# A change to a kernel

A Trainium2 kernel in raw Bass. Each change is traced through the code before it is run; then its result is given, and at the end why.

## The inputs

The reference program's inputs, by name, type and shape:

~~~text
x: float32 [32, 112, 256]
ctx_1024: float32 [32, 375, 256]
L0_attn_Wq: float32 [256, 256]
L0_attn_bq: float32 [256]
L0_attn_Wk: float32 [256, 256]
L0_attn_bk: float32 [256]
L0_attn_Wv: float32 [256, 256]
L0_attn_bv: float32 [256]
L0_attn_Wo: float32 [256, 256]
L0_attn_bo: float32 [256]
L0_xattn_Wq: float32 [256, 256]
L0_xattn_bq: float32 [256]
L0_xattn_Wk: float32 [256, 256]
L0_xattn_bk: float32 [256]
L0_xattn_Wv: float32 [256, 256]
L0_xattn_bv: float32 [256]
L0_xattn_Wo: float32 [256, 256]
L0_xattn_bo: float32 [256]
L0_ffn_w_gate: float32 [768, 256]
L0_ffn_w_up: float32 [768, 256]
L0_ffn_w_down: float32 [256, 768]
~~~

## The kernel

This version passes the check below. Parts that the changes do not touch are left out, as marked.

~~~python
from contextlib import ExitStack
import numpy as np
import concourse.bass as bass
from concourse import mybir
F32 = mybir.dt.float32
F32R = mybir.dt.float32r
BF16 = mybir.dt.bfloat16
I16 = mybir.dt.int16
U16 = mybir.dt.uint16
ALU = mybir.AluOpType
ACT = mybir.ActivationFunctionType
AX = mybir.AxisListType
B, L, S, D = 32, 112, 375, 256
H, HD = 16, 16
P = 128
KT = D // P
OCT, QUAD = 8, 4
NC = 3
C = S // NC
SP = S + 1
NU = KT * NC
QW = QUAD * L
HALF_ROWS = QUAD * HD
BANK = 512
SCALE = HD ** -0.5
EPS = 1e-5
F = 768
FT = F // P
GT = 4 * L
NG = B * L // GT
QBLK = 32
QMAX = 2.0 ** 15 - 1.0
WMAX = 2.0 ** 3 - 1.0
TINY = 1e-12
SIGQ = 65536.0
LOW = 15
HIGH = -16
STAGES = 7
FIRST = 1 - STAGES
LOOP_FROM = 2
LOOP_PAIRS = (B - STAGES - LOOP_FROM) // 2
LOOP_TO = LOOP_FROM + 2 * LOOP_PAIRS
WORK_USES = (
# ... lines 44 to 48 left out
SLOT_USES = (
# ... lines 50 to 52 left out
WORK_OF = {use: bank for bank, uses in enumerate(WORK_USES) for use, _ in uses}
SLOT_OF = {unit: slot for slot, uses in enumerate(SLOT_USES) for unit, _ in uses}
def before(uses, use, batch):
    place = [u for u, _ in uses].index(use)
    i = batch - uses[place][1]
    while i >= FIRST:
        for name, stage in reversed(uses[:place]):
            if 0 <= i + stage < B:
                yield name, i + stage
        place, i = len(uses), i - 1
class Batch:
    def __init__(self, pair, off):
        self.pair, self.off = pair, off
        self.par = off % 2
        self.looped = not isinstance(pair, int)
    def plus(self, d):
        return Batch(self.pair, self.off + d)
    def back(self, d):
        return Batch(self.pair, self.off - d)
    def exists(self):
        return self.looped or 0 <= self.off < B
# ... lines 74 to 80 left out
        return sum(1 for _ in before(WORK_USES[WORK_OF[use]], use, self.off))
# ... lines 82 to 86 left out
        last = sum(1 for _ in before(uses, use, self.off + 2 * (LOOP_PAIRS - 1)))
# ... lines 88 to 92 left out
def wait(eng, sem, value):
    if isinstance(value, int) and value <= 0:
        return
    eng.wait_ge(sem, value)
def decoder(nc, a, out, x2_dram):
    with ExitStack() as persist:
        def keep(name, shape, dt=F32):
            return persist.enter_context(nc.sbuf_tensor(name, shape, dt))
        ident = keep("ident", [P, P])
        x2T_all = keep("x2T_all", [P, KT, B * L])
        xmax_all = keep("xmax_all", [P, B])
        wT = {n: [keep(f"{n}T_{p}", [P, KT, F], F32R) for p in ("hi", "lo")] for n in ("w_up", "w_gate")}
        w_down = keep("w_down", [P, KT, F])
# ... lines 106 to 110 left out
class AttentionConstants:
    def __init__(self, ctx, nc, a, x2T_all):
        def sb(name, shape, dt=F32):
            return ctx.enter_context(nc.sbuf_tensor(name, shape, dt))
        self.a = a
        self.const_ld = ctx.enter_context(nc.semaphore("const_ld"))
        self.cleared = ctx.enter_context(nc.semaphore("alibi_cleared"))
# ... lines 118 to 134 left out
        N_CONST = len(names) + len(columns) + len(rows) + 7
# ... lines 136 to 152 left out
        for dst, src in ((self.mask8, "mask8"), (self.even_odd, "even_odd"), (self.sel_raw, "sel")):
# ... lines 154 to 164 left out
def quantise_weights(nc, a, ident, wT, w_down, constants):
    NB = KT * F // QBLK
    with ExitStack() as ctx:
        def sb(name, shape, dt=F32):
            return ctx.enter_context(nc.sbuf_tensor(name, shape, dt))
        def sem(name):
            return ctx.enter_context(nc.semaphore(name))
# ... lines 172 to 176 left out
        scale = {n: sb(f"scale_{n}", [P, NB]) for n in order}
        inverse = {n: sb(f"inverse_{n}", [P, NB]) for n in order}
        bank = [ctx.enter_context(nc.psum_tensor(f"wbank{p}", [P, BANK], F32)) for p in range(2)]
        HALF = F // 2
        N_FILLS = 2 * KT
        loaded = {n: sem(f"loaded_{n}") for n in order}
        ident_ld, step_done, value_done = sem("ident_ld"), sem("step_done"), sem("value_done")
        turned, hi_done, lo_done = sem("turned"), sem("hi_done"), sem("lo_done")
        block = ctx.enter_context(nc.Block())
        @block.sync
        def _(sp):
            for n in load_order:
                sp.dma_start(raw[n][:].rearrange("p (t b) e -> p t (b e)", t=a[n].shape[0] // P),
                             a[n].rearrange("(t p) i -> p t i", p=P)).then_inc(loaded[n], 16)
            sp.dma_start(ident[:], a["ident"]).then_inc(ident_ld, 16)
            constants.load_weights(sp, constants.names)
# ... lines 193 to 223 left out
        def _(pool):
            constants.clear_alibi(pool)
        @block.scalar
        def _(act):
            constants.load_columns(act)
            constants.load_rows(act)
            constants.load_alibi(act)
            for f in range(2 * N_FILLS):
                n, k, h = order[f // N_FILLS], (f // 2) % KT, f % 2
                act.wait_ge(turned, f + 1)
                act.activation(wT[n][0][:, k, h * HALF:(h + 1) * HALF], bank[f % 2][:, 0:HALF], ACT.Copy)\
                    .then_inc(hi_done, 1)
        @block.tensor
        def _(pe):
            pe.wait_ge(ident_ld, 16)
            for f in range(2 * N_FILLS):
                e, k, h = f // N_FILLS, (f // 2) % KT, f % 2
                pe.wait_ge(value_done, (1, 3)[e])
                if f >= 2:
                    pe.wait_ge(lo_done, f - 1)
                rows = value[order[e]][:].rearrange("p (t b) e -> p t (b e)", t=FT)
                for j in range(FT // 2):
                    ins = pe.transpose(bank[f % 2][:, j * P:(j + 1) * P],
                                       rows[:, h * (FT // 2) + j, k * P:(k + 1) * P], ident[:])
                ins.then_inc(turned, 1)
def attention(nc, a, ident, x2T_all, xmax_all, x2_dram, constants):
    with ExitStack() as ctx:
        def sb(name, shape, dt=F32):
            return ctx.enter_context(nc.sbuf_tensor(name, shape, dt))
        def sem(name):
            return ctx.enter_context(nc.semaphore(name))
# ... lines 255 to 257 left out
        half = sb("half", [P, 1])
# ... lines 259 to 300 left out
        score = [ctx.enter_context(nc.psum_tensor(f"score{p}", [P, 2, BANK], F32)) for p in range(2)]
        work = [ctx.enter_context(nc.psum_tensor(f"work{p}", [P, BANK], F32)) for p in range(2)]
        outX = ctx.enter_context(nc.psum_tensor("outX", [P, KT, 2 * L], F32))
        maxT = ctx.enter_context(nc.psum_tensor("maxT", [P, BANK], F32))
# ... lines 305 to 346 left out
        block = ctx.enter_context(nc.Block())
# ... lines 348 to 362 left out
            def step(n0, n1, n2, n3, n4, n5, n6):
                if n5:
                    load_x(n5)
                    load_ctx(n5)
                if n0:
                    save_x2(n0)
# ... lines 369 to 409 left out
            def step(n0, n1, n2, n3, n4, n5, n6):
                if n5:
                    add_output_bias(n5)
                if n4:
                    diagonal_queries(n4, 0)
                if n2:
                    inverse_root(n2, 1)
                if n6:
                    diagonal_keys(n6, 0)
                    diagonal_keys(n6, 1)
                if n4:
                    diagonal_queries(n4, 1)
                if n5:
                    inverse_root(n5, 0)
                    add_output_bias_2(n5)
# ... lines 425 to 687 left out
            def largest(n):
                dve.wait_ge(x2_done, n.times(1, 1))
                dve.tensor_reduce(xmax_all[0:L, bass.ds(n.times(1), 1)], x2[:], AX.X, ALU.max,
                                  apply_absolute_value=True).then_inc(xmax_done, 1)
# ... lines 692 to 1024 left out
def feed_forward(nc, out, x2_dram, ident, x2T_all, xmax_all, wT, w_down):
    with ExitStack() as keep:
        def sb(name, shape, dt=F32):
            return keep.enter_context(nc.sbuf_tensor(name, shape, dt))
        U = sb("U", [P, NG, FT, GT])
        up_q = sb("up_q", [P, NG, FT, GT], I16)
        tiny = {n: sb(n, [P, 1]) for n in (
            "x_scale", "x_inv", "up_scale", "up_inv", "gate_scale", "gate_inv",
            "glu_unit", "glu_scale", "glu_inv", "h_unit", "h_scale", "h_inv")}
        ones = sb("ones", [P, P])
        wd = [t[:].rearrange("p k n -> p (k n)").rearrange("p (m n) -> p m n", m=FT) for t in wT["w_gate"]]
        with ExitStack() as parts:
            xh = [[parts.enter_context(nc.sbuf_tensor(f"xq{q}_{p}", [P, KT, GT], F32R)) for p in ("hi", "lo")]
                  for q in range(2)]
            gate_product(nc, x2T_all, xmax_all, wT["w_gate"], ident, ones, U, xh, tiny)
            gated(nc, x2T_all, wT["w_up"], w_down, wd, ident, ones, U, up_q, xh, tiny)
            hidden_values(nc, x2T_all, wT["w_up"], w_down, ident, ones, U, up_q, xh, tiny)
        down(nc, out, x2_dram, x2T_all, wT["w_up"], wd, U, up_q, tiny)
class GlobalMax:
    def __init__(self, ctx, nc, name, ones, ident, bank):
        self.ones, self.ident, self.bank = ones, ident, bank
        self.diag = ctx.enter_context(nc.sbuf_tensor(f"{name}_diag", [P, P], F32))
        self.col = ctx.enter_context(nc.sbuf_tensor(f"{name}_col", [P, 1], F32))
        self.top = ctx.enter_context(nc.sbuf_tensor(f"{name}_top", [P, 1], F32))
        self.col_done = ctx.enter_context(nc.semaphore(f"{name}_col_done"))
        self.diag_done = ctx.enter_context(nc.semaphore(f"{name}_diag_done"))
        self.spread = ctx.enter_context(nc.semaphore(f"{name}_spread"))
        self.top_done = ctx.enter_context(nc.semaphore(f"{name}_top_done"))
    def vector(self, dve, maxima):
        self.spread_out(dve, maxima)
        self.gather(dve)
    def spread_out(self, dve, maxima):
        dve.tensor_reduce(self.col[:], maxima, AX.X, ALU.max).then_inc(self.col_done, 1)
        dve.wait_ge(self.col_done, 1)
        dve.tensor_scalar(self.diag[:], self.ident[:], self.col[:, 0:1], None, ALU.mult).then_inc(self.diag_done, 1)
    def gather(self, dve):
        dve.wait_ge(self.spread, 1)
        dve.tensor_reduce(self.top[:], self.bank, AX.X, ALU.max).then_inc(self.top_done, 1)
        dve.wait_ge(self.top_done, 1)
    def tensor(self, pe):
        pe.wait_ge(self.diag_done, 1)
        pe.matmul(self.bank, self.ones[:], self.diag[:], start=True, stop=True).then_inc(self.spread, 1)
HG = FT // 2
NH = 2 * NG
def xpart(x2T_all, g, part_):
    return x2T_all[:].bitcast(I16)[:, :, bass.ds(g * (2 * GT) + part_ * GT, GT)]
def half_of(t, g, h):
    return t[:, bass.ds(g, 1), h * HG:(h + 1) * HG, :].rearrange("p o m t -> p (o m) t")
def over_groups(eng, step):
    for g in range(2):
        step(g, g, False)
    with eng.Fori(1, NG // 2 - 1) as r:
        for p in range(2):
            step(r * 2 + p, p, False)
    for g in (NG - 2, NG - 1):
        step(g, g % 2, g == NG - 1)
def float_parts(act, x2T_all, xh, g, p, product, x_parts):
    wait(act, product, g * 2 - 2)
    act.activation(xh[p][0][:], xpart(x2T_all, g, 0), ACT.Copy)
    act.activation(xh[p][1][:], xpart(x2T_all, g, 1), ACT.Copy).then_inc(x_parts, 1)
def products(pe, w, xh, bank, g, p, x_parts, product, freed):
    pe.wait_ge(x_parts, g + 1)
    for h in range(2):
        wait(pe, freed, g * 2 + (h - 1))
        for m in range(h * HG, (h + 1) * HG):
            for k in range(KT):
                lhs = [x[:, k, m * P:(m + 1) * P] for x in w]
                rhs = [x[:, k, :] for x in xh[p]]
                dst = bank[h][:, m % HG, 0:GT]
                pe.matmul(dst, lhs[0], rhs[0], start=(k == 0), stop=False)
                pe.matmul(dst, lhs[0], rhs[1], start=False, stop=False)
                ins = pe.matmul(dst, lhs[1], rhs[0], start=False, stop=(k == KT - 1))
        ins.then_inc(product, 1)
class Steps:
    def __init__(self, dve, sem):
        self.dve, self.sem, self.count = dve, sem, 0
    def done(self, ins):
        self.count += 1
        ins.then_inc(self.sem, 1)
        self.dve.wait_ge(self.sem, self.count)
    def quantiser(self, top, unit, scale, inv):
        self.done(self.dve.tensor_scalar(scale[:], top[:], unit[:, 0:1], None, ALU.mult))
        self.done(self.dve.tensor_scalar(scale[:], scale[:], 1.0 / QMAX, TINY, ALU.mult, ALU.max))
        self.done(self.dve.reciprocal(inv[:], scale[:]))
        self.done(self.dve.tensor_scalar(inv[:], inv[:], unit[:, 0:1], None, ALU.mult))
def gate_product(nc, x2T_all, xmax_all, w_gate, ident, ones, U, xh, tiny):
    with ExitStack() as ctx:
        def sem(name):
            return ctx.enter_context(nc.semaphore(name))
        xq = ctx.enter_context(nc.sbuf_tensor("xq", [P, KT, GT], I16))
        maxima = ctx.enter_context(nc.sbuf_tensor("gate_maxima", [P, NG], F32))
        bank = [ctx.enter_context(nc.psum_tensor(f"gbank{h}", [P, HG, BANK], F32)) for h in range(2)]
        spread = [ctx.enter_context(nc.psum_tensor(f"gspread{p}", [P, BANK], F32)) for p in range(2)]
        ones_done, steps, xq_done, xpart_done = (sem(f"g{n}") for n in ("ones_done", "steps", "xq_done", "xpart_done"))
        x_parts, product, stored, maxed = (sem(f"g{n}") for n in ("x_parts", "product", "stored", "maxed"))
        top = [GlobalMax(ctx, nc, n, ones, ident, spread[k][:, 0:P]) for k, n in enumerate(("x_top", "gate_top"))]
        block = ctx.enter_context(nc.Block())
        @block.gpsimd
        def _(pool):
            pool.memset(ones[:], 1.0).then_inc(ones_done, 1)
        @block.scalar
        def _(act):
            def parts(g, p):
                act.wait_ge(xpart_done, g + 1)
                float_parts(act, x2T_all, xh, g, p, product, x_parts)
            def step(g, p, last):
                if not last:
                    parts(g + 1, 1 - p)
                for h in range(2):
                    act.wait_ge(product, g * 2 + (h + 1))
                    act.activation(half_of(U, g, h), bank[h][:, :, 0:GT], ACT.Copy).then_inc(stored, 1)
            parts(0, 0)
            over_groups(act, step)
        @block.vector
        def _(dve):
            def quantise_x(g):
                wait(dve, xpart_done, g)
                dve.tensor_scalar(xq[:], x2T_all[:, :, bass.ds(g * GT, GT)], tiny["x_inv"][:, 0:1], None,
                                  ALU.mult).then_inc(xq_done, 1)
                dve.wait_ge(xq_done, g + 1)
                dve.tensor_scalar(xpart(x2T_all, g, 0), xq[:], HIGH, None, ALU.bitwise_and)
                dve.tensor_scalar(xpart(x2T_all, g, 1), xq[:], LOW, None, ALU.bitwise_and).then_inc(xpart_done, 1)
            def step(g, p, last):
                if not last:
                    quantise_x(g + 1)
                dve.wait_ge(stored, g * 2 + 2)
                dve.tensor_reduce(maxima[:, bass.ds(g, 1)], U[:, bass.ds(g, 1)], AX.XYZ, ALU.max,
                                  apply_absolute_value=True).then_inc(maxed, 1)
            top[0].vector(dve, xmax_all[:])
            small = Steps(dve, steps)
            small.done(dve.tensor_scalar(tiny["x_scale"][:], top[0].top[:], 1.0 / QMAX, TINY, ALU.mult, ALU.max))
            small.done(dve.reciprocal(tiny["x_inv"][:], tiny["x_scale"][:]))
            quantise_x(0)
            over_groups(dve, step)
            dve.wait_ge(maxed, NG)
            top[1].vector(dve, maxima[:])
            small.quantiser(top[1].top, tiny["x_scale"], tiny["gate_scale"], tiny["gate_inv"])
        @block.tensor
        def _(pe):
            pe.wait_ge(ones_done, 1)
            top[0].tensor(pe)
            over_groups(pe, lambda g, p, last: products(pe, w_gate, xh, bank, g, p, x_parts, product, stored))
            top[1].tensor(pe)
def gated(nc, x2T_all, w_up, w_down, wd, ident, ones, U, up_q, xh, tiny):
    with ExitStack() as ctx:
        def sem(name):
            return ctx.enter_context(nc.semaphore(name))
        room = up_q[:].rearrange("p g m t -> p (g m t)")
        N = HG * GT
        sig = [room[:, 2 * k * N:2 * (k + 1) * N].bitcast(F32).rearrange("p (m t) -> p m t", m=HG) for k in range(2)]
        gate_q = [room[:, (4 + k) * N:(5 + k) * N].rearrange("p (m t) -> p m t", m=HG) for k in range(2)]
        sig_q = [room[:, (6 + k) * N:(7 + k) * N].bitcast(U16).rearrange("p (m t) -> p m t", m=HG) for k in range(2)]
        maxima = {n: ctx.enter_context(nc.sbuf_tensor(f"{n}_maxima", [P, NH], F32)) for n in ("up", "glu")}
        bank = [ctx.enter_context(nc.psum_tensor(f"ubank{h}", [P, HG, BANK], F32)) for h in range(2)]
        spare = [ctx.enter_context(nc.psum_tensor(f"uspare{p}", [P, BANK], F32)) for p in range(2)]
        turned, hi_done, lo_done, steps = (sem(f"u{n}") for n in ("turned", "hi_done", "lo_done", "steps"))
        x_parts, product, up_maxed = (sem(f"u{n}") for n in ("x_parts", "product", "maxed"))
        gate_q_done, sig_done, sig_q_done = sem("gate_q_done"), sem("sig_done"), sem("sig_q_done")
        glu_done, glu_maxed = sem("glu_done"), sem("glu_maxed")
        top = {n: GlobalMax(ctx, nc, f"{n}_top", ones, ident, spare[k][:, 0:P]) for k, n in enumerate(("up", "glu"))}
        N_FILLS = 2 * KT
        block = ctx.enter_context(nc.Block())
        def down_part(half, f):
            return wd[half][:, (f % 2) * HG:(f % 2 + 1) * HG, (f // 2) * P:(f // 2 + 1) * P]
        @block.scalar
        def _(act):
            for f in range(N_FILLS):
                act.wait_ge(turned, f + 1)
                act.activation(down_part(0, f), spare[f % 2][:, 0:HG * P].rearrange("p (m n) -> p m n", m=HG),
                               ACT.Copy).then_inc(hi_done, 1)
            def sigmoid(g, h):
                wait(act, glu_done, g * 2 + (h - 1))
                act.activation(gate_q[h], half_of(U, g, h), ACT.Copy, scale=tiny["gate_inv"][:, 0:1])\
                    .then_inc(gate_q_done, 1)
                act.wait_ge(gate_q_done, g * 2 + (h + 1))
                act.activation(sig[h], gate_q[h], ACT.Sigmoid, scale=tiny["gate_scale"][:, 0:1]).then_inc(sig_done, 1)
                act.wait_ge(sig_done, g * 2 + (h + 1))
                act.activation(sig_q[h], sig[h], ACT.Copy, scale=SIGQ).then_inc(sig_q_done, 1)
            def step(g, p, last):
                if not last:
                    float_parts(act, x2T_all, xh, g + 1, 1 - p, product, x_parts)
                sigmoid(g, 0)
                sigmoid(g, 1)
            float_parts(act, x2T_all, xh, 0, 0, product, x_parts)
            over_groups(act, step)
        @block.vector
        def _(dve):
            for f in range(N_FILLS):
                dve.wait_ge(hi_done, f + 1)
                dve.tensor_tensor(down_part(1, f), spare[f % 2][:, 0:HG * P].rearrange("p (m n) -> p m n", m=HG),
                                  down_part(0, f).bitcast(F32), ALU.subtract).then_inc(lo_done, 1)
            def largest_up(g, h):
                dve.wait_ge(product, g * 2 + (h + 1))
                dve.tensor_reduce(maxima["up"][:, bass.ds(g * 2 + h, 1)], bank[h][:, :, 0:GT], AX.XY, ALU.max,
                                  apply_absolute_value=True).then_inc(up_maxed, 1)
            def glu(g, h):
                dve.wait_ge(sig_q_done, g * 2 + (h + 1))
                dve.tensor_tensor(half_of(U, g, h), gate_q[h], sig_q[h], ALU.mult).then_inc(glu_done, 1)
            def largest_glu(g, h):
                dve.wait_ge(glu_done, g * 2 + (h + 1))
                dve.tensor_reduce(maxima["glu"][:, bass.ds(g * 2 + h, 1)], half_of(U, g, h), AX.XY, ALU.max,
                                  apply_absolute_value=True).then_inc(glu_maxed, 1)
            def step(g, p, last):
                for h in range(2):
                    largest_up(g, h)
                    glu(g, h)
                    if h:
                        largest_glu(g, 0)
                    elif not isinstance(g, int) or g > 0:
                        largest_glu(g - 1, 1)
            over_groups(dve, step)
            dve.wait_ge(up_maxed, NH)
            top["up"].spread_out(dve, maxima["up"][:])
            largest_glu(NG - 1, 1)
            dve.wait_ge(glu_maxed, NH)
            top["glu"].spread_out(dve, maxima["glu"][:])
            top["up"].gather(dve)
            small = Steps(dve, steps)
            small.quantiser(top["up"].top, tiny["x_scale"], tiny["up_scale"], tiny["up_inv"])
            top["glu"].gather(dve)
            small.done(dve.tensor_scalar(tiny["glu_unit"][:], tiny["gate_scale"][:], 1.0 / SIGQ, None, ALU.mult))
            small.quantiser(top["glu"].top, tiny["glu_unit"], tiny["glu_scale"], tiny["glu_inv"])
        @block.tensor
        def _(pe):
            for f in range(N_FILLS):
                if f >= 2:
                    pe.wait_ge(lo_done, f - 1)
                for j in range(HG):
                    m = (f % 2) * HG + j
                    ins = pe.transpose(spare[f % 2][:, j * P:(j + 1) * P], w_down[:, f // 2, m * P:(m + 1) * P], ident[:])
                ins.then_inc(turned, 1)
            over_groups(pe, lambda g, p, last: products(pe, w_up, xh, bank, g, p, x_parts, product, up_maxed))
            pe.wait_ge(lo_done, N_FILLS)
            top["up"].tensor(pe)
            top["glu"].tensor(pe)
def hidden_values(nc, x2T_all, w_up, w_down, ident, ones, U, up_q, xh, tiny):
    with ExitStack() as ctx:
        def sem(name):
            return ctx.enter_context(nc.semaphore(name))
        ints = w_down[:].rearrange("p k n -> p (k n)").bitcast(I16)
        glu_q = [ints[:, h * HG * GT:(h + 1) * HG * GT].rearrange("p (m t) -> p m t", m=HG) for h in range(2)]
        maxima = ctx.enter_context(nc.sbuf_tensor("h_maxima", [P, NH], F32))
        bank = [ctx.enter_context(nc.psum_tensor(f"hbank{h}", [P, HG, BANK], F32)) for h in range(2)]
        spread = ctx.enter_context(nc.psum_tensor("hspread", [P, BANK], F32))
        x_parts, product, steps = (sem(f"h{n}") for n in ("x_parts", "product", "steps"))
        glu_q_done, up_q_done, h_done, h_maxed = sem("glu_q_done"), sem("up_q_done"), sem("h_done"), sem("h_maxed")
        top = GlobalMax(ctx, nc, "h_top", ones, ident, spread[:, 0:P])
        block = ctx.enter_context(nc.Block())
        @block.scalar
        def _(act):
            def step(g, p, last):
                if not last:
                    float_parts(act, x2T_all, xh, g + 1, 1 - p, product, x_parts)
                for h in range(2):
                    wait(act, h_done, g * 2 + (h - 1))
                    act.activation(glu_q[h], half_of(U, g, h), ACT.Copy, scale=tiny["glu_inv"][:, 0:1])\
                        .then_inc(glu_q_done, 1)
                    act.wait_ge(product, g * 2 + (h + 1))
                    act.activation(half_of(up_q, g, h), bank[h][:, :, 0:GT], ACT.Copy, scale=tiny["up_inv"][:, 0:1])\
                        .then_inc(up_q_done, 1)
            float_parts(act, x2T_all, xh, 0, 0, product, x_parts)
            over_groups(act, step)
        @block.vector
        def _(dve):
            def hidden(g, h):
                dve.wait_ge(glu_q_done, g * 2 + (h + 1))
                dve.wait_ge(up_q_done, g * 2 + (h + 1))
                dve.tensor_tensor(half_of(U, g, h), glu_q[h], half_of(up_q, g, h), ALU.mult).then_inc(h_done, 1)
            def largest(g, h):
                dve.wait_ge(h_done, g * 2 + (h + 1))
                dve.tensor_reduce(maxima[:, bass.ds(g * 2 + h, 1)], half_of(U, g, h), AX.XY, ALU.max,
                                  apply_absolute_value=True).then_inc(h_maxed, 1)
            def step(g, p, last):
                hidden(g, 0)
                if not isinstance(g, int) or g > 0:
                    largest(g - 1, 1)
                hidden(g, 1)
                largest(g, 0)
            over_groups(dve, step)
            largest(NG - 1, 1)
            dve.wait_ge(h_maxed, NH)
            top.vector(dve, maxima[:])
            small = Steps(dve, steps)
            small.done(dve.tensor_scalar(tiny["h_unit"][:], tiny["glu_scale"][:], tiny["up_scale"][:, 0:1], None, ALU.mult))
            small.quantiser(top.top, tiny["h_unit"], tiny["h_scale"], tiny["h_inv"])
        @block.tensor
        def _(pe):
            over_groups(pe, lambda g, p, last: products(pe, w_up, xh, bank, g, p, x_parts, product, up_q_done))
            top.tensor(pe)
def down(nc, out, x2_dram, x2T_all, w_up, wd, U, up_q, tiny):
    TG = GT // L
    PAIR = 2 * L
    with ExitStack() as ctx:
        def sb(name, shape, dt=F32):
            return ctx.enter_context(nc.sbuf_tensor(name, shape, dt))
        def sem(name):
            return ctx.enter_context(nc.semaphore(name))
        room = x2T_all[:].rearrange("p k n -> p (k n)")
# ... lines 1323 to 1336 left out
        half = sb("fhalf", [L, 1])
        obank = [ctx.enter_context(nc.psum_tensor(f"obank{p}", [P, BANK], F32)) for p in range(4)]
# ... lines 1339 to 1344 left out
        block = ctx.enter_context(nc.Block())
        @block.sync
        def _(sp):
            def load(n, par):
                sp.dma_start(x2[par], x2_dram[bass.ds(n, 1)].rearrange("o l d -> (o l) d")).then_inc(x2_ld[par], 16)
            def store(n, par, count):
                sp.wait_ge(res_done, count)
                sp.dma_start(out[bass.ds(n, 1)].rearrange("o l d -> (o l) d"), res[par]).then_inc(out_st[par], 16)
            for t in range(TG):
                load(t, t)
            with sp.Fori(0, NG - 1) as g:
                for t in range(TG):
                    sp.wait_ge(resid_done, g * TG + (t + 1))
                    load(g * TG + (t + TG), t)
                    store(g * TG + t, t % 2, g * TG + (t + 1))
            for t in range(TG):
                store(B - TG + t, t % 2, B - TG + t + 1)
            for p in range(2):
                sp.wait_ge(out_st[p], 16 * (B // 2))
        @block.gpsimd
        def _(pool):
            pool.memset(half[:], -0.5).then_inc(half_done, 1)
            pool.wait_ge(half_done, 1)
            def root(count, p):
                pool.wait_ge(fvar_done, count)
                pool.tensor_tensor(rstd[p][:], vare[p][:], half[:], ALU.pow).then_inc(frstd_done, 1)
            with pool.Fori(0, NG) as g:
                for t in range(TG):
                    root(g * TG + (t + 1), t % 2)
        @block.scalar
        def _(act):
            def ints(g, q):
                wait(act, split_done, g * 2 + (q - 1))
                act.activation(hq[q], U[:, bass.ds(g, 1), :, q * PAIR:(q + 1) * PAIR].rearrange("p o m t -> p (o m) t"),
                               ACT.Copy, scale=tiny["h_inv"][:, 0:1]).then_inc(ints_done, 1)
            def floats(g, q):
                act.wait_ge(split_done, g * 2 + (q + 1))
# ... lines 1382 to 1409 left out
                dve.scalar_tensor_tensor(r[p], obank[t][0:L, 0:D], tiny["h_scale"][:, 0:1][0:L], x2[t],
                                         ALU.mult, ALU.add).then_inc(resid_done, 1)
# ... lines 1412 to 1461 left out
_INS = {"x": "x", "ctx_1024": "ctx",
# ... lines 1463 to 1471 left out
        for _ in range(3):
# ... lines 1473 to 1488 left out
def kernel(**inputs):
# ... lines 1490 to 1495 left out
    for short, v in given.items():
        arrays[f"in_{short}"] = v
        aps[short] = nc.dram_tensor(f"in_{short}", v.shape, mybir.dt.from_np(v.dtype), kind="ExternalInput").ap()
    out = nc.dram_tensor("out_0", (B, L, D), F32, kind="ExternalOutput").ap()
    x2_dram = nc.dram_tensor("x2_scratch", (B, L, D), F32, kind="Internal").ap()
# ... lines 1501 to 1504 left out
~~~

## The check

Each version is built for the chip and then run in the instruction-level simulator with its race detector on. The run must end, and the outputs must be finite and agree with the reference within bounds. A version can fail by a data race, a semaphore race, a deadlock, NaN or inf, wrong values, a read of memory that it has not written, or a refusal by the build. The simulator fills memory that was never written with NaN and refuses most reads of bytes that still belong to an earlier tile. The race detector takes semaphore waits and drains, with what follows from them, as order. Queue order serves between TensorE's matmuls and transposes, except in the row-tile case below; on another engine it does not order a compute instruction's write after an earlier compute instruction's read, whatever the distance. It also counts as data races, when nothing orders them, two engines on one PSUM bank and 32-partition quadrant, reads included; two matmuls from different row tiles of one tiling mode into one bank and quadrant; and two Pool instructions in which different Q7 cores both read or both write the same 16 partitions, the cores being counted from each operand's start partition. A wait on an engine's compute instruction covers its earlier compute instructions. Most reads of SBUF or PSUM bytes last written under another tensor's name are refused, padding included.

## Change 1, to the kernel above

~~~diff
--- before.py
+++ after.py
@@ -1036,9 +1036,7 @@
         with ExitStack() as parts:
             xh = [[parts.enter_context(nc.sbuf_tensor(f"xq{q}_{p}", [P, KT, GT], F32R)) for p in ("hi", "lo")]
                   for q in range(2)]
-            gate_product(nc, x2T_all, xmax_all, wT["w_gate"], ident, ones, U, xh, tiny)
-            gated(nc, x2T_all, wT["w_up"], w_down, wd, ident, ones, U, up_q, xh, tiny)
-            hidden_values(nc, x2T_all, wT["w_up"], w_down, ident, ones, U, up_q, xh, tiny)
+            gate_and_up(nc, x2T_all, xmax_all, wT["w_gate"], wT["w_up"], w_down, wd, ident, ones, U, up_q, xh, tiny)
         down(nc, out, x2_dram, x2T_all, wT["w_up"], wd, U, up_q, tiny)
 class GlobalMax:
     def __init__(self, ctx, nc, name, ones, ident, bank):
@@ -1078,23 +1076,6 @@
             step(r * 2 + p, p, False)
     for g in (NG - 2, NG - 1):
         step(g, g % 2, g == NG - 1)
-def float_parts(act, x2T_all, xh, g, p, product, x_parts):
-    wait(act, product, g * 2 - 2)
-    act.activation(xh[p][0][:], xpart(x2T_all, g, 0), ACT.Copy)
-    act.activation(xh[p][1][:], xpart(x2T_all, g, 1), ACT.Copy).then_inc(x_parts, 1)
-def products(pe, w, xh, bank, g, p, x_parts, product, freed):
-    pe.wait_ge(x_parts, g + 1)
-    for h in range(2):
-        wait(pe, freed, g * 2 + (h - 1))
-        for m in range(h * HG, (h + 1) * HG):
-            for k in range(KT):
-                lhs = [x[:, k, m * P:(m + 1) * P] for x in w]
-                rhs = [x[:, k, :] for x in xh[p]]
-                dst = bank[h][:, m % HG, 0:GT]
-                pe.matmul(dst, lhs[0], rhs[0], start=(k == 0), stop=False)
-                pe.matmul(dst, lhs[0], rhs[1], start=False, stop=False)
-                ins = pe.matmul(dst, lhs[1], rhs[0], start=False, stop=(k == KT - 1))
-        ins.then_inc(product, 1)
 class Steps:
     def __init__(self, dve, sem):
         self.dve, self.sem, self.count = dve, sem, 0
@@ -1107,34 +1088,107 @@
         self.done(self.dve.tensor_scalar(scale[:], scale[:], 1.0 / QMAX, TINY, ALU.mult, ALU.max))
         self.done(self.dve.reciprocal(inv[:], scale[:]))
         self.done(self.dve.tensor_scalar(inv[:], inv[:], unit[:, 0:1], None, ALU.mult))
-def gate_product(nc, x2T_all, xmax_all, w_gate, ident, ones, U, xh, tiny):
+def gate_and_up(nc, x2T_all, xmax_all, w_gate, w_up, w_down, wd, ident, ones, U, up_q, xh, tiny):
+    GATE, UP, HIDDEN = 0, 1, 2
+    N = HG * GT
+    N_FILLS = 2 * KT
     with ExitStack() as ctx:
+        def sb(name, shape, dt=F32):
+            return ctx.enter_context(nc.sbuf_tensor(name, shape, dt))
         def sem(name):
             return ctx.enter_context(nc.semaphore(name))
-        xq = ctx.enter_context(nc.sbuf_tensor("xq", [P, KT, GT], I16))
-        maxima = ctx.enter_context(nc.sbuf_tensor("gate_maxima", [P, NG], F32))
+        xq = sb("xq", [P, KT, GT], I16)
+        maxima = {n: sb(f"{n}_maxima", [P, NH]) for n in ("gate", "up", "glu", "h")}
+        room = up_q[:].rearrange("p g m t -> p (g m t)")
+        sig = [room[:, 2 * k * N:2 * (k + 1) * N].bitcast(F32).rearrange("p (m t) -> p m t", m=HG) for k in range(2)]
+        gate_q = [room[:, (4 + k) * N:(5 + k) * N].rearrange("p (m t) -> p m t", m=HG) for k in range(2)]
+        sig_q = [room[:, (6 + k) * N:(7 + k) * N].bitcast(U16).rearrange("p (m t) -> p m t", m=HG) for k in range(2)]
+        ints = w_down[:].rearrange("p k n -> p (k n)").bitcast(I16)
+        glu_q = [ints[:, h * N:(h + 1) * N].rearrange("p (m t) -> p m t", m=HG) for h in range(2)]
         bank = [ctx.enter_context(nc.psum_tensor(f"gbank{h}", [P, HG, BANK], F32)) for h in range(2)]
-        spread = [ctx.enter_context(nc.psum_tensor(f"gspread{p}", [P, BANK], F32)) for p in range(2)]
+        spare = [ctx.enter_context(nc.psum_tensor(f"gspare{p}", [P, BANK], F32)) for p in range(2)]
         ones_done, steps, xq_done, xpart_done = (sem(f"g{n}") for n in ("ones_done", "steps", "xq_done", "xpart_done"))
-        x_parts, product, stored, maxed = (sem(f"g{n}") for n in ("x_parts", "product", "stored", "maxed"))
-        top = [GlobalMax(ctx, nc, n, ones, ident, spread[k][:, 0:P]) for k, n in enumerate(("x_top", "gate_top"))]
+        x_parts, product = sem("x_parts"), sem("product")
+        gate_stored, gate_maxed, gate_ready = sem("gate_stored"), sem("gate_maxed"), sem("gate_ready")
+        turned, hi_done, lo_done = sem("d_turned"), sem("d_hi_done"), sem("d_lo_done")
+        up_maxed, scales_ready = sem("up_maxed"), sem("scales_ready")
+        gate_q_done, sig_done, sig_q_done = sem("gate_q_done"), sem("sig_done"), sem("sig_q_done")
+        glu_done, glu_maxed = sem("glu_done"), sem("glu_maxed")
+        glu_q_done, up_q_done, h_done, h_maxed = sem("glu_q_done"), sem("up_q_done"), sem("h_done"), sem("h_maxed")
+        TURN = HG * P
+        places = {"x": spare[1][:, TURN:TURN + P], "gate": spare[1][:, TURN:TURN + P], "up": spare[1][:, TURN:TURN + P],
+                  "glu": spare[0][:, TURN:TURN + P], "h": spare[1][:, TURN:TURN + P]}
+        top = {n: GlobalMax(ctx, nc, f"{n}_top", ones, ident, place) for n, place in places.items()}
         block = ctx.enter_context(nc.Block())
+        def down_part(half, f):
+            return wd[half][:, (f % 2) * HG:(f % 2 + 1) * HG, (f // 2) * P:(f // 2 + 1) * P]
+        def turned_rows(f):
+            return spare[f % 2][:, 0:TURN].rearrange("p (m n) -> p m n", m=HG)
         @block.gpsimd
         def _(pool):
             pool.memset(ones[:], 1.0).then_inc(ones_done, 1)
         @block.scalar
         def _(act):
-            def parts(g, p):
-                act.wait_ge(xpart_done, g + 1)
-                float_parts(act, x2T_all, xh, g, p, product, x_parts)
-            def step(g, p, last):
+            def parts(stage, g, p):
+                wait(act, product, g * 2 + (stage * NH - 2))
+                act.activation(xh[p][0][:], xpart(x2T_all, g, 0), ACT.Copy)
+                act.activation(xh[p][1][:], xpart(x2T_all, g, 1), ACT.Copy).then_inc(x_parts, 1)
+            def store_gate(g, h):
+                act.wait_ge(product, g * 2 + (h + 1))
+                act.activation(half_of(U, g, h), bank[h][:, :, 0:GT], ACT.Copy).then_inc(gate_stored, 1)
+            def gate_step(g, p, last):
+                store_gate(g, 0)
+                if last:
+                    parts(UP, 0, 0)
+                else:
+                    act.wait_ge(xpart_done, g + 2)
+                    parts(GATE, g + 1, 1 - p)
+                store_gate(g, 1)
+            def down_high(f):
+                act.wait_ge(turned, f + 1)
+                act.activation(down_part(0, f), turned_rows(f), ACT.Copy).then_inc(hi_done, 1)
+            def sigmoid(g, h):
+                wait(act, glu_done, g * 2 + (h - 1))
+                act.activation(gate_q[h], half_of(U, g, h), ACT.Copy, scale=tiny["gate_inv"][:, 0:1])\
+                    .then_inc(gate_q_done, 1)
+                act.wait_ge(gate_q_done, g * 2 + (h + 1))
+                act.activation(sig[h], gate_q[h], ACT.Sigmoid, scale=tiny["gate_scale"][:, 0:1]).then_inc(sig_done, 1)
+                act.wait_ge(sig_done, g * 2 + (h + 1))
+                act.activation(sig_q[h], sig[h], ACT.Copy, scale=SIGQ).then_inc(sig_q_done, 1)
+            def up_step(g, p, last):
+                sigmoid(g, 0)
+                if isinstance(g, int) and g == 0:
+                    down_high(2)
+                    down_high(3)
+                if last:
+                    parts(HIDDEN, 0, 0)
+                else:
+                    parts(UP, g + 1, 1 - p)
+                sigmoid(g, 1)
+            def glu_integers(g, h):
+                wait(act, h_done, g * 2 + (h - 1))
+                act.activation(glu_q[h], half_of(U, g, h), ACT.Copy, scale=tiny["glu_inv"][:, 0:1])\
+                    .then_inc(glu_q_done, 1)
+            def up_integers(g, h):
+                act.wait_ge(product, g * 2 + (HIDDEN * NH + h + 1))
+                act.activation(half_of(up_q, g, h), bank[h][:, :, 0:GT], ACT.Copy, scale=tiny["up_inv"][:, 0:1])\
+                    .then_inc(up_q_done, 1)
+            def hidden_step(g, p, last):
+                up_integers(g, 0)
+                glu_integers(g, 0)
                 if not last:
-                    parts(g + 1, 1 - p)
-                for h in range(2):
-                    act.wait_ge(product, g * 2 + (h + 1))
-                    act.activation(half_of(U, g, h), bank[h][:, :, 0:GT], ACT.Copy).then_inc(stored, 1)
-            parts(0, 0)
-            over_groups(act, step)
+                    parts(HIDDEN, g + 1, 1 - p)
+                up_integers(g, 1)
+                glu_integers(g, 1)
+            act.wait_ge(xpart_done, 1)
+            parts(GATE, 0, 0)
+            over_groups(act, gate_step)
+            down_high(0)
+            down_high(1)
+            act.wait_ge(gate_ready, 1)
+            over_groups(act, up_step)
+            act.wait_ge(scales_ready, 1)
+            over_groups(act, hidden_step)
         @block.vector
         def _(dve):
             def quantise_x(g):
@@ -1144,173 +1198,138 @@
                 dve.wait_ge(xq_done, g + 1)
                 dve.tensor_scalar(xpart(x2T_all, g, 0), xq[:], HIGH, None, ALU.bitwise_and)
                 dve.tensor_scalar(xpart(x2T_all, g, 1), xq[:], LOW, None, ALU.bitwise_and).then_inc(xpart_done, 1)
-            def step(g, p, last):
+            def largest_of_U(n, stored, maxed, g, h):
+                dve.wait_ge(stored, g * 2 + (h + 1))
+                dve.tensor_reduce(maxima[n][:, bass.ds(g * 2 + h, 1)], half_of(U, g, h), AX.XY, ALU.max,
+                                  apply_absolute_value=True).then_inc(maxed, 1)
+            def largest_gate(g, h):
+                largest_of_U("gate", gate_stored, gate_maxed, g, h)
+            def gate_step(g, p, last):
+                if not isinstance(g, int) or g > 0:
+                    largest_gate(g - 1, 1)
                 if not last:
                     quantise_x(g + 1)
-                dve.wait_ge(stored, g * 2 + 2)
-                dve.tensor_reduce(maxima[:, bass.ds(g, 1)], U[:, bass.ds(g, 1)], AX.XYZ, ALU.max,
-                                  apply_absolute_value=True).then_inc(maxed, 1)
-            top[0].vector(dve, xmax_all[:])
-            small = Steps(dve, steps)
-            small.done(dve.tensor_scalar(tiny["x_scale"][:], top[0].top[:], 1.0 / QMAX, TINY, ALU.mult, ALU.max))
-            small.done(dve.reciprocal(tiny["x_inv"][:], tiny["x_scale"][:]))
-            quantise_x(0)
-            over_groups(dve, step)
-            dve.wait_ge(maxed, NG)
-            top[1].vector(dve, maxima[:])
-            small.quantiser(top[1].top, tiny["x_scale"], tiny["gate_scale"], tiny["gate_inv"])
-        @block.tensor
-        def _(pe):
-            pe.wait_ge(ones_done, 1)
-            top[0].tensor(pe)
-            over_groups(pe, lambda g, p, last: products(pe, w_gate, xh, bank, g, p, x_parts, product, stored))
-            top[1].tensor(pe)
-def gated(nc, x2T_all, w_up, w_down, wd, ident, ones, U, up_q, xh, tiny):
-    with ExitStack() as ctx:
-        def sem(name):
-            return ctx.enter_context(nc.semaphore(name))
-        room = up_q[:].rearrange("p g m t -> p (g m t)")
-        N = HG * GT
-        sig = [room[:, 2 * k * N:2 * (k + 1) * N].bitcast(F32).rearrange("p (m t) -> p m t", m=HG) for k in range(2)]
-        gate_q = [room[:, (4 + k) * N:(5 + k) * N].rearrange("p (m t) -> p m t", m=HG) for k in range(2)]
-        sig_q = [room[:, (6 + k) * N:(7 + k) * N].bitcast(U16).rearrange("p (m t) -> p m t", m=HG) for k in range(2)]
-        maxima = {n: ctx.enter_context(nc.sbuf_tensor(f"{n}_maxima", [P, NH], F32)) for n in ("up", "glu")}
-        bank = [ctx.enter_context(nc.psum_tensor(f"ubank{h}", [P, HG, BANK], F32)) for h in range(2)]
-        spare = [ctx.enter_context(nc.psum_tensor(f"uspare{p}", [P, BANK], F32)) for p in range(2)]
-        turned, hi_done, lo_done, steps = (sem(f"u{n}") for n in ("turned", "hi_done", "lo_done", "steps"))
-        x_parts, product, up_maxed = (sem(f"u{n}") for n in ("x_parts", "product", "maxed"))
-        gate_q_done, sig_done, sig_q_done = sem("gate_q_done"), sem("sig_done"), sem("sig_q_done")
-        glu_done, glu_maxed = sem("glu_done"), sem("glu_maxed")
-        top = {n: GlobalMax(ctx, nc, f"{n}_top", ones, ident, spare[k][:, 0:P]) for k, n in enumerate(("up", "glu"))}
-        N_FILLS = 2 * KT
-        block = ctx.enter_context(nc.Block())
-        def down_part(half, f):
-            return wd[half][:, (f % 2) * HG:(f % 2 + 1) * HG, (f // 2) * P:(f // 2 + 1) * P]
-        @block.scalar
-        def _(act):
-            for f in range(N_FILLS):
-                act.wait_ge(turned, f + 1)
-                act.activation(down_part(0, f), spare[f % 2][:, 0:HG * P].rearrange("p (m n) -> p m n", m=HG),
-                               ACT.Copy).then_inc(hi_done, 1)
-            def sigmoid(g, h):
-                wait(act, glu_done, g * 2 + (h - 1))
-                act.activation(gate_q[h], half_of(U, g, h), ACT.Copy, scale=tiny["gate_inv"][:, 0:1])\
-                    .then_inc(gate_q_done, 1)
-                act.wait_ge(gate_q_done, g * 2 + (h + 1))
-                act.activation(sig[h], gate_q[h], ACT.Sigmoid, scale=tiny["gate_scale"][:, 0:1]).then_inc(sig_done, 1)
-                act.wait_ge(sig_done, g * 2 + (h + 1))
-                act.activation(sig_q[h], sig[h], ACT.Copy, scale=SIGQ).then_inc(sig_q_done, 1)
-            def step(g, p, last):
-                if not last:
-                    float_parts(act, x2T_all, xh, g + 1, 1 - p, product, x_parts)
-                sigmoid(g, 0)
-                sigmoid(g, 1)
-            float_parts(act, x2T_all, xh, 0, 0, product, x_parts)
-            over_groups(act, step)
-        @block.vector
-        def _(dve):
-            for f in range(N_FILLS):
+                largest_gate(g, 0)
+            def down_low(f):
                 dve.wait_ge(hi_done, f + 1)
-                dve.tensor_tensor(down_part(1, f), spare[f % 2][:, 0:HG * P].rearrange("p (m n) -> p m n", m=HG),
-                                  down_part(0, f).bitcast(F32), ALU.subtract).then_inc(lo_done, 1)
+                dve.tensor_tensor(down_part(1, f), turned_rows(f), down_part(0, f).bitcast(F32), ALU.subtract)\
+                    .then_inc(lo_done, 1)
             def largest_up(g, h):
-                dve.wait_ge(product, g * 2 + (h + 1))
+                dve.wait_ge(product, g * 2 + (UP * NH + h + 1))
                 dve.tensor_reduce(maxima["up"][:, bass.ds(g * 2 + h, 1)], bank[h][:, :, 0:GT], AX.XY, ALU.max,
                                   apply_absolute_value=True).then_inc(up_maxed, 1)
             def glu(g, h):
                 dve.wait_ge(sig_q_done, g * 2 + (h + 1))
                 dve.tensor_tensor(half_of(U, g, h), gate_q[h], sig_q[h], ALU.mult).then_inc(glu_done, 1)
             def largest_glu(g, h):
-                dve.wait_ge(glu_done, g * 2 + (h + 1))
-                dve.tensor_reduce(maxima["glu"][:, bass.ds(g * 2 + h, 1)], half_of(U, g, h), AX.XY, ALU.max,
-                                  apply_absolute_value=True).then_inc(glu_maxed, 1)
-            def step(g, p, last):
-                for h in range(2):
-                    largest_up(g, h)
-                    glu(g, h)
-                    if h:
-                        largest_glu(g, 0)
-                    elif not isinstance(g, int) or g > 0:
-                        largest_glu(g - 1, 1)
-            over_groups(dve, step)
+                largest_of_U("glu", glu_done, glu_maxed, g, h)
+            def up_step(g, p, last):
+                largest_up(g, 0)
+                glu(g, 0)
+                if isinstance(g, int) and g == 0:
+                    down_low(2)
+                    down_low(3)
+                else:
+                    largest_glu(g - 1, 1)
+                largest_up(g, 1)
+                glu(g, 1)
+                largest_glu(g, 0)
+            def hidden(g, h):
+                dve.wait_ge(glu_q_done, g * 2 + (h + 1))
+                dve.wait_ge(up_q_done, g * 2 + (h + 1))
+                dve.tensor_tensor(half_of(U, g, h), glu_q[h], half_of(up_q, g, h), ALU.mult).then_inc(h_done, 1)
+            def largest_hidden(g, h):
+                largest_of_U("h", h_done, h_maxed, g, h)
+            def hidden_step(g, p, last):
+                hidden(g, 0)
+                if not isinstance(g, int) or g > 0:
+                    largest_hidden(g - 1, 1)
+                hidden(g, 1)
+                largest_hidden(g, 0)
+            top["x"].vector(dve, xmax_all[:])
+            small = Steps(dve, steps)
+            small.done(dve.tensor_scalar(tiny["x_scale"][:], top["x"].top[:], 1.0 / QMAX, TINY, ALU.mult, ALU.max))
+            small.done(dve.reciprocal(tiny["x_inv"][:], tiny["x_scale"][:]))
+            quantise_x(0)
+            over_groups(dve, gate_step)
+            largest_gate(NG - 1, 1)
+            dve.wait_ge(gate_maxed, NH)
+            top["gate"].spread_out(dve, maxima["gate"][:])
+            down_low(0)
+            down_low(1)
+            top["gate"].gather(dve)
+            small.quantiser(top["gate"].top, tiny["x_scale"], tiny["gate_scale"], tiny["gate_inv"])
+            dve.tensor_scalar(tiny["glu_unit"][:], tiny["gate_scale"][:], 1.0 / SIGQ, None, ALU.mult)\
+                .then_inc(gate_ready, 1)
+            over_groups(dve, up_step)
             dve.wait_ge(up_maxed, NH)
             top["up"].spread_out(dve, maxima["up"][:])
             largest_glu(NG - 1, 1)
             dve.wait_ge(glu_maxed, NH)
             top["glu"].spread_out(dve, maxima["glu"][:])
             top["up"].gather(dve)
-            small = Steps(dve, steps)
             small.quantiser(top["up"].top, tiny["x_scale"], tiny["up_scale"], tiny["up_inv"])
             top["glu"].gather(dve)
-            small.done(dve.tensor_scalar(tiny["glu_unit"][:], tiny["gate_scale"][:], 1.0 / SIGQ, None, ALU.mult))
+            dve.wait_ge(gate_ready, 1)
             small.quantiser(top["glu"].top, tiny["glu_unit"], tiny["glu_scale"], tiny["glu_inv"])
+            dve.tensor_scalar(tiny["h_unit"][:], tiny["glu_scale"][:], tiny["up_scale"][:, 0:1], None, ALU.mult)\
+                .then_inc(scales_ready, 1)
+            over_groups(dve, hidden_step)
+            largest_hidden(NG - 1, 1)
+            dve.wait_ge(h_maxed, NH)
+            top["h"].vector(dve, maxima["h"][:])
+            small.quantiser(top["h"].top, tiny["h_unit"], tiny["h_scale"], tiny["h_inv"])
         @block.tensor
         def _(pe):
-            for f in range(N_FILLS):
+            def products(stage, w, g, p, h, freed, freed_before):
+                pe.wait_ge(x_parts, g + (stage * NG + 1))
+                if isinstance(g, int) and g == 0:
+                    if freed_before is not None:
+                        pe.wait_ge(freed_before, NH - 1 + h)
+                else:
+                    pe.wait_ge(freed, g * 2 + (h - 1))
+                for m in range(h * HG, (h + 1) * HG):
+                    for k in range(KT):
+                        lhs = [x[:, k, m * P:(m + 1) * P] for x in w]
+                        rhs = [x[:, k, :] for x in xh[p]]
+                        dst = bank[h][:, m % HG, 0:GT]
+                        pe.matmul(dst, lhs[0], rhs[0], start=(k == 0), stop=False)
+                        pe.matmul(dst, lhs[0], rhs[1], start=False, stop=False)
+                        ins = pe.matmul(dst, lhs[1], rhs[0], start=False, stop=(k == KT - 1))
+                ins.then_inc(product, 1)
+            def turn_down(f):
                 if f >= 2:
                     pe.wait_ge(lo_done, f - 1)
                 for j in range(HG):
                     m = (f % 2) * HG + j
                     ins = pe.transpose(spare[f % 2][:, j * P:(j + 1) * P], w_down[:, f // 2, m * P:(m + 1) * P], ident[:])
                 ins.then_inc(turned, 1)
-            over_groups(pe, lambda g, p, last: products(pe, w_up, xh, bank, g, p, x_parts, product, up_maxed))
-            pe.wait_ge(lo_done, N_FILLS)
-            top["up"].tensor(pe)
-            top["glu"].tensor(pe)
-def hidden_values(nc, x2T_all, w_up, w_down, ident, ones, U, up_q, xh, tiny):
-    with ExitStack() as ctx:
-        def sem(name):
-            return ctx.enter_context(nc.semaphore(name))
-        ints = w_down[:].rearrange("p k n -> p (k n)").bitcast(I16)
-        glu_q = [ints[:, h * HG * GT:(h + 1) * HG * GT].rearrange("p (m t) -> p m t", m=HG) for h in range(2)]
-        maxima = ctx.enter_context(nc.sbuf_tensor("h_maxima", [P, NH], F32))
-        bank = [ctx.enter_context(nc.psum_tensor(f"hbank{h}", [P, HG, BANK], F32)) for h in range(2)]
-        spread = ctx.enter_context(nc.psum_tensor("hspread", [P, BANK], F32))
-        x_parts, product, steps = (sem(f"h{n}") for n in ("x_parts", "product", "steps"))
-        glu_q_done, up_q_done, h_done, h_maxed = sem("glu_q_done"), sem("up_q_done"), sem("h_done"), sem("h_maxed")
-        top = GlobalMax(ctx, nc, "h_top", ones, ident, spread[:, 0:P])
-        block = ctx.enter_context(nc.Block())
-        @block.scalar
-        def _(act):
-            def step(g, p, last):
-                if not last:
-                    float_parts(act, x2T_all, xh, g + 1, 1 - p, product, x_parts)
+            def gate_step(g, p, last):
                 for h in range(2):
-                    wait(act, h_done, g * 2 + (h - 1))
-                    act.activation(glu_q[h], half_of(U, g, h), ACT.Copy, scale=tiny["glu_inv"][:, 0:1])\
-                        .then_inc(glu_q_done, 1)
-                    act.wait_ge(product, g * 2 + (h + 1))
-                    act.activation(half_of(up_q, g, h), bank[h][:, :, 0:GT], ACT.Copy, scale=tiny["up_inv"][:, 0:1])\
-                        .then_inc(up_q_done, 1)
-            float_parts(act, x2T_all, xh, 0, 0, product, x_parts)
-            over_groups(act, step)
-        @block.vector
-        def _(dve):
-            def hidden(g, h):
-                dve.wait_ge(glu_q_done, g * 2 + (h + 1))
-                dve.wait_ge(up_q_done, g * 2 + (h + 1))
-                dve.tensor_tensor(half_of(U, g, h), glu_q[h], half_of(up_q, g, h), ALU.mult).then_inc(h_done, 1)
-            def largest(g, h):
-                dve.wait_ge(h_done, g * 2 + (h + 1))
-                dve.tensor_reduce(maxima[:, bass.ds(g * 2 + h, 1)], half_of(U, g, h), AX.XY, ALU.max,
-                                  apply_absolute_value=True).then_inc(h_maxed, 1)
-            def step(g, p, last):
-                hidden(g, 0)
-                if not isinstance(g, int) or g > 0:
-                    largest(g - 1, 1)
-                hidden(g, 1)
-                largest(g, 0)
-            over_groups(dve, step)
-            largest(NG - 1, 1)
-            dve.wait_ge(h_maxed, NH)
-            top.vector(dve, maxima[:])
-            small = Steps(dve, steps)
-            small.done(dve.tensor_scalar(tiny["h_unit"][:], tiny["glu_scale"][:], tiny["up_scale"][:, 0:1], None, ALU.mult))
-            small.quantiser(top.top, tiny["h_unit"], tiny["h_scale"], tiny["h_inv"])
-        @block.tensor
-        def _(pe):
-            over_groups(pe, lambda g, p, last: products(pe, w_up, xh, bank, g, p, x_parts, product, up_q_done))
-            top.tensor(pe)
+                    products(GATE, w_gate, g, p, h, gate_stored, None)
+            def up_step(g, p, last):
+                products(UP, w_up, g, p, 0, up_maxed, gate_stored)
+                if isinstance(g, int) and g == 0:
+                    pe.wait_ge(lo_done, 2)
+                    top["gate"].tensor(pe)
+                    turn_down(2)
+                    pe.wait_ge(top["gate"].top_done, 1)
+                    turn_down(3)
+                products(UP, w_up, g, p, 1, up_maxed, gate_stored)
+            def hidden_step(g, p, last):
+                for h in range(2):
+                    products(HIDDEN, w_up, g, p, h, up_q_done, up_maxed)
+                if isinstance(g, int) and g == 0:
+                    top["up"].tensor(pe)
+                    top["glu"].tensor(pe)
+            pe.wait_ge(ones_done, 1)
+            top["x"].tensor(pe)
+            over_groups(pe, gate_step)
+            turn_down(0)
+            turn_down(1)
+            over_groups(pe, up_step)
+            over_groups(pe, hidden_step)
+            top["h"].tensor(pe)
 def down(nc, out, x2_dram, x2T_all, w_up, wd, U, up_q, tiny):
     TG = GT // L
     PAIR = 2 * L
~~~

### Trace

1. Hunks in order.
 - `feed_forward`: the three calls become one `gate_and_up`.
 - `float_parts` and `products` (module level) are removed and redefined inside the new function.
 - New allocations: `xq`, four `maxima` of [P, 16], views in `up_q` and `w_down`, `bank` of 2×3 PSUM banks, `spare` of 2 banks, new semaphores and five `GlobalMax` objects on columns 384:512 of the spares.
 - ACT: gate, up and hidden steps in one stream, with offsets `stage * NH` on `product`.
 - DVE: the gate maximum is now taken per half, `down_low` is split 0,1 / 2,3, and `gate_ready` and `scales_ready` replace block ends.
 - PE: products take `freed` and `freed_before`, transposes sit among products, and `top[...]` calls move.

2. Constants: GT=448, NG=8, NH=16, HG=3, N=1344. PSUM is 6+2=8 banks, the full 16 KiB. TURN=384 and 384+128=512, so each place stays inside its bank.

3. SBUF per partition: U 86016, up_q 43008, x2T_all 28672, wT 24576, w_down 6144, xh 14336, ident 512, ones 512, xmax_all 128. That is 203904. Twelve `tiny`, even at 32 B each, add 384. New: xq 1792, maxima 256, five diag 2560, ten columns at 32 B 320. Total 209216 against about 212,800. Lines 106-110 of `decoder` are left out; the printed growth over `gate_product` is only about 2 KB, and the printed sum fits.

4. Gate stage, xh reuse. `parts` waits `product >= g*2 + (stage*NH - 2)`. For group 1 the value is 0, with xh[1] unused before. For group 4 it is 6, products of groups 0-2 done, and xh[0] was last read by group 2. In the last step `parts(UP, 0, 0)` waits 14: group 6, the last user of xh[0], is done. ACT had already waited xpart_done 8 in step 6.

5. Gate banks. PE at g=1, h=0 waits gate_stored 1, the store of (0,0); at g=4, h=1 it waits 8, the store of (3,1). Group 0 has no wait, and the banks are new in this block. Does ACT block on DVE while DVE blocks on ACT? ACT step g stores (g,0), then wants xpart_done g+2. DVE reaches `quantise_x(g+1)` after gate_stored 2g, which ACT gave in step g-1. There is no cycle.

6. Gate maxima: DVE takes (g-1,1) and (g,0) in each step, and (7,1) afterwards: 16 increments, matching `gate_maxed, NH`. Each half waits `stored >= g*2 + h + 1`.

7. Boundary to UP, bank[0]: `freed_before` waits gate_stored 15, which is the store of (7,0); h=1 waits 16. x_parts there is 9, supplied inside ACT's last gate step. Both close.

8. Transposed w_down overwrites w_gate. Could `down_high(0)` write wd[0] while gate matmuls read it? It waits `turned >= 1`, incremented by a PE transpose issued after all gate products. The Trainium skill's TensorE page says matmuls complete in program order, so their reads are past. `down_low` follows through hi_done.

9. spare[1] has several users. The x maximum is read by `gather`, then top_done, x_inv, xpart_done, x_parts and PE, so `turn_down(1)` comes after it. `top["gate"].tensor` is preceded by `pe.wait_ge(lo_done, 2)`: DVE has read f=1, and ACT read before it through hi_done. `turn_down(3)` is preceded by the wait on the gate `top_done`, so it cannot collide with the gather. `turn_down(2)` uses spare[0], freed by lo_done 1, while DVE reads the other bank. The Trainium skill's PSUM page makes bank and quadrant the unit, and these differ in bank.

10. Does this opening deadlock? PE: turn 0, turn 1, UP(0,0), lo_done 2, gate top, turn 2, top_done, turn 3, UP(0,1). DVE: spread_out, low 0, low 1, gather, quantiser, gate_ready, largest_up(0,0) at product 17, glu(0,0), low 2, low 3. ACT: high 0, high 1, gate_ready, sigmoid(0,0), high 2, high 3, parts, sigmoid(0,1). Low 0 and 1 need high 0 and 1, which need the turns. The gather needs PE's gate top, which needs low 1, earlier on DVE. Glu(0,0) needs sigmoid(0,0), before high 2. UP(0,1) needs nothing from DVE's low 2 or 3. Every wait looks backwards.

11. `gate_ready` is on glu_unit, after the quantiser's own waits, so gate_scale and gate_inv are complete for ACT. ACT's reading of U that ACT wrote is ordered by gate_stored, DVE and gate_ready. DVE's rewriting of U in `glu` follows its own maximum read through gate_maxed 16.

12. UP stage. ACT `parts(UP, 1, 1)` waits product 16, all of gate group 7. For group 4 it waits 22, UP through group 2. `largest_up` waits 17 for (0,0), 26 for (4,1), 32 for (7,1). PE frees by up_maxed 2g+h-1, so 8 at (4,1) is the reading of (3,1). Sigmoid waits glu_done 1 at (1,0) and 15 at (7,1), the glu two halves earlier, which protects gate_q, sig and sig_q of that h. glu_maxed: (0,0), then two per later step, then (7,1), 16 in all.

13. Boundary to HIDDEN. `parts(HIDDEN, 0, 0)` waits 30, UP group 6 done. PE waits x_parts 17 and up_maxed 15, then 16. DVE's gather of "up" waits for PE, which first runs both HIDDEN products of group 0; they use freed_before, not up_q_done, so no circle with ACT's wait on scales_ready arises.

14. The old `pe.wait_ge(lo_done, N_FILLS)` is gone. Can the "up" matmul meet `down_low(3)` on spare[1]? It waits the up `diag_done`, issued by DVE after down_low(3); the check says a wait covers earlier instructions of that engine, and low 3 itself followed high 3. The glu matmul on spare[0] is covered likewise.

15. up_q holds sig, gate_q and sig_q in its first 8N of 16N elements. `up_integers(0,0)` overwrites sig[0]. ACT has waited scales_ready, which DVE raises after the last glu and its sig_q_done wait, so all ACT and DVE readers are past. glu_q lies in w_down: 2N×2 = 5376 of 6144 bytes; its transposes completed before turned 4, which ACT waited.

16. HIDDEN counts. ACT waits 33 at (0,0), 42 at (4,1), 48 at (7,1). PE frees by up_q_done 1 at (1,0), 8 at (4,1). `parts(HIDDEN,1,1)` waits 32, the last UP product. glu_q[h] is rewritten after h_done 2g+h-1. `hidden` waits both integer semaphores, so ACT's read of U precedes DVE's write.

17. Is h_unit read on DVE without a wait? Only scales_ready is incremented, and DVE never waits for it. The Trainium skill's VectorE page warns that queue position alone does not make such a read safe. Here ACT waits scales_ready, then increments up_q_done, and DVE waits that in `hidden`; the chain completes long before the h quantiser. glu_unit has its direct `dve.wait_ge(gate_ready, 1)`.

18. The h matmul on spare[1] waits its diag_done, later on DVE than the up gather. Each new semaphore has one incrementing engine. `Steps` is created once and keeps its count on gsteps. New operands stay legal: GpSimd touches only `ones`, and `down_low` has one PSUM input.

19. Weighing: no fault was found. The riskiest access is the reuse of spare[1] around the gate maximum and `turn_down(3)`, closed by `pe.wait_ge(top["gate"].top_done, 1)` and `pe.wait_ge(lo_done, 2)`. Space beside the unseen persistent tensors is the remaining doubt. The forecast is that the version passes.

Verdict before the run: it passes the check (chance of passing: 90 in 100).

### Result

The version passed the check. It also gave the right result on a Trainium2 chip.

## Why change 1 passed

A near version failed with a data race:

~~~text
PsumBankConflict: PSUM bank conflict (core 0): PE WRITE(gspare0) and the earlier Activation READ(gspare0) both use PSUM bank 6, partitions 0-31, and nothing orders them: the earlier instruction is Activation instruction #1630 and engine PE is only synchronized with Activation instructions through #1629.
Prior Instruction I-7413 : ACT Activation wait:S[d_turned]>=1 out=[dt.float32r@w_gateT_hi_set:[[1536, 128], [256, 3], [1, 128]]] in=[dt.float32@gspare0_set:[[512, 128], [1, 384]], 0, 1, 0] func=ActivationFunctionType.Copy  update:S[d_hi_done]++1
[cut]
~~~

From that version to this one:

~~~diff
--- before.py
+++ after.py
@@ -1117,5 +1117,5 @@
         glu_q_done, up_q_done, h_done, h_maxed = sem("glu_q_done"), sem("up_q_done"), sem("h_done"), sem("h_maxed")
         TURN = HG * P
-        places = {"x": spare[1][:, TURN:TURN + P], "gate": spare[0][:, TURN:TURN + P], "up": spare[1][:, TURN:TURN + P],
+        places = {"x": spare[1][:, TURN:TURN + P], "gate": spare[1][:, TURN:TURN + P], "up": spare[1][:, TURN:TURN + P],
                   "glu": spare[0][:, TURN:TURN + P], "h": spare[1][:, TURN:TURN + P]}
         top = {n: GlobalMax(ctx, nc, f"{n}_top", ones, ident, place) for n, place in places.items()}
@@ -1311,6 +1311,8 @@
                 products(UP, w_up, g, p, 0, up_maxed, gate_stored)
                 if isinstance(g, int) and g == 0:
+                    pe.wait_ge(lo_done, 2)
                     top["gate"].tensor(pe)
                     turn_down(2)
+                    pe.wait_ge(top["gate"].top_done, 1)
                     turn_down(3)
                 products(UP, w_up, g, p, 1, up_maxed, gate_stored)
~~~

The tightest place is the `gate` maximum, whose PE matmul shares a spare bank with the transposes of `w_down`. `GlobalMax.tensor` waits only on `diag_done`. DVE raises that in `spread_out`, before `down_low(0)` and `down_low(1)`, so it vouches for neither those reads nor `down_high(0)`.

The near version put the result in `spare[0]` without a further wait. Its message names a PE write of `gspare0` against the ACT read that waits `S[d_turned]>=1` and updates `d_hi_done`, which is `down_high(0)`. PE was ordered only through #1629, likely the last gate store, which `gate_stored` 16 and `diag_done` carry.

Here the place is `spare[1]`, and `pe.wait_ge(lo_done, 2)` precedes the matmul. `lo_done` 2 follows `down_low(1)`, which waited `hi_done` 2, so both ACT and DVE reads of both spares are over. `pe.wait_ge(top["gate"].top_done, 1)` then keeps `turn_down(3)` off `spare[1]` until the gather has read it. `turn_down(2)` uses the other bank. Either new wait removed alone is not run.

The deciding rule, different engines on one PSUM bank and quadrant with nothing ordering them, stands in the message, and the Trainium skill's PSUM page makes it a real collision when the two accesses happen at the same time.

The trace in hindsight. The forecast was right. Step 9 decided it, naming both new PE waits, though it does not say that `diag_done` precedes the `down_low` reads. Step 12 is false in "15 at (7,1)": `g * 2 + (h - 1)` gives 14, which is glu(6,1); the protection it claims still holds. Step 6 is false in "(g-1,1) and (g,0) in each step": step 0 takes only (0,0), and 1 + 14 + 1 = 16. Step 3 leaned on left-out `decoder` lines; the pass settles that the build found space.

To carry over. When a matmul is moved among transposes that share spare PSUM banks, check that the semaphore it waits on was raised after every other engine's last read of that bank, and that the next transpose into the bank waits for the matmul's own reader.
